# A change to a kernel

A Trainium2 kernel in raw Bass for eight cores. Each change is traced through the code before it is run; then its result is given, and at the end why.

## The inputs

The reference program's inputs, by name, type and shape, before any split over the cores:

~~~text
x: float32 [4, 256, 128]
ctx_768: float32 [4, 256, 96]
L0_xattn_ln1_g: float32 [128]
L0_xattn_ln1_b: float32 [128]
L0_xattn_ln2_g: float32 [128]
L0_xattn_ln2_b: float32 [128]
L0_xattn_ln3_g: float32 [128]
L0_xattn_ln3_b: float32 [128]
L0_xattn_sa_wq: float32 [128, 1024]
L0_xattn_sa_wk: float32 [128, 1024]
L0_xattn_sa_wv: float32 [128, 1024]
L0_xattn_sa_wo: float32 [1024, 128]
L0_xattn_sa_bo: float32 [128]
L0_xattn_ca_wq: float32 [128, 1024]
L0_xattn_ca_wk: float32 [96, 1024]
L0_xattn_ca_wv: float32 [96, 1024]
L0_xattn_ca_wo: float32 [1024, 128]
L0_xattn_ca_bo: float32 [128]
L0_xattn_ff_w1: float32 [128, 1024]
L0_xattn_ff_b1: float32 [1024]
L0_xattn_ff_w2: float32 [512, 128]
L0_xattn_ff_b2: float32 [128]
L1_xattn_ln1_g: float32 [128]
L1_xattn_ln1_b: float32 [128]
L1_xattn_ln2_g: float32 [128]
L1_xattn_ln2_b: float32 [128]
L1_xattn_ln3_g: float32 [128]
L1_xattn_ln3_b: float32 [128]
L1_xattn_sa_wq: float32 [128, 128]
L1_xattn_sa_bq: float32 [128]
L1_xattn_sa_wk: float32 [128, 128]
L1_xattn_sa_bk: float32 [128]
L1_xattn_sa_wv: float32 [128, 128]
L1_xattn_sa_bv: float32 [128]
L1_xattn_sa_wo: float32 [128, 128]
L1_xattn_sa_bo: float32 [128]
L1_xattn_ca_wq: float32 [128, 128]
L1_xattn_ca_bq: float32 [128]
L1_xattn_ca_wk: float32 [128, 96]
L1_xattn_ca_bk: float32 [128]
L1_xattn_ca_wv: float32 [128, 96]
L1_xattn_ca_bv: float32 [128]
L1_xattn_ca_wo: float32 [128, 128]
L1_xattn_ca_bo: float32 [128]
L1_xattn_mlp_w1: float32 [512, 128]
L1_xattn_mlp_b1: float32 [512]
L1_xattn_mlp_w2: float32 [128, 512]
L1_xattn_mlp_b2: float32 [128]
~~~

## The kernel

This version passes the check below. Parts that the changes do not touch are left out, as marked.

~~~python
from contextlib import ExitStack
import numpy as np
import concourse.bass as bass
from concourse import mybir
F32 = mybir.dt.float32
F32R = mybir.dt.float32r
ACT = mybir.ActivationFunctionType
ALU = mybir.AluOpType
AX = mybir.AxisListType
CORES = 8
P = 128
BATCHES, S, D, DC = 4, 256, 128, 96
OWN = S * BATCHES // CORES
HEADS = 16
HD0 = 64
SLOT = 32
DF = 512
TT = S // P
EPS = 1e-5
SCALE0, SCALE1 = 64 ** -0.5, 8 ** -0.5
UNITS = [(0, 0, 0), (0, 0, 1), (0, 1, 0), (0, 1, 1), (1, 0, 0), (1, 1, 0)]
BLOCKS = 8
LAST_GATE, LAST_UP = ("gate", 0, TT - 1), ("up", 0, TT - 1)
LN_G, LN_B = 0, 6
FF_B1 = 12
MLP_B1 = 20
MASK = 24
N_COLS = 26
ORDER = {
    "pe": """
        warm00 warm00 warm00 warm00 warm00 warm00 warm00 warm00 ln00 ctx10 warm00 ln01 v12 q00 k00 q01 S00 k01 S01 q02 v00 S02
        k02 S03 v01 T00 v02 q03 S04 k03 S05 k12 T01 T02 S06 v03 S07 T03 T04 k10 S10 PV00 T05 k11 S11 k13 PV01 S12 T06 S13 T07
        PV02 o00 S14 S15 T10 PV03 o01 S16 T11 T12 o02 o03 T13 PV10 v13 PV11 T14 ln10 v10 S17 q20 q21 T15 T16 o10 o11 PV12 S20
        T17 S21 o12 PV13 S22 S23 T20 o13 T21 v11 S24 S25 T22 PV20 ln11 S26 T23 S27 T24 q30 q31 PV21 T25 S30 S31 o20 PV22 S32 S33
        T26 T27 o21 o22 T30 S34 S35 T31 PV23 S36 T32 S37 T33 PV30 T34 T35 o23 PV31 T36 T37 PV32 o30 o31 PV33 ln20 o32 vbias00
        o33 gate00 up00 down00 ln21 warm00 gate01 up01 warm00 warm00 warm00 ln30 down01 k41 k40 q41 ln31 q40 k42 k43 S40 v41 v40
        S41 k50 S42 T40 S43 T41 k51 S44 v50 S45 T42 PV40 T43 S46 R40 vbias01 S47 T44 T45 R41 PV41 R42 T46 T47 PV42 R43 o40 PV43
        o41 o42 o43 warm00 warm00 warm00 warm00 ln40 q50 q51 S50 warm00 warm00 warm00 warm00 S51 S52 T50 S53 T51 R50 S54 T52
        PV50 S55 T53 R51 S56 T54 o50 PV51 S57 T55 o51 T56 R52 warm00 warm00 T57 PV52 warm00 R53 PV53 o52 o53 warm00 warm00
        warm00 warm00 warm00 ln50 up10 warm00 up11 warm00 down10
    """,
    "act": """
        wsplit00 ctx10 wsplit01 v12 wsplit02 q00 k00 q01 wsplit03 k01 S00 q02 S01 v00 k02 S02 v01 S03 v02 q03 k03 S04 k12 S05
        T01 v03 S06 T03 k10 S07 S10 T05 PV00 k11 k13 S11 PV01 S12 T07 S13 PV02 S14 PV03 T11 T13 PV10 v13 S15 S16 PV11 v10 S17
        q21 T15 q20 PV12 T17 S20 S21 PV13 S22 S23 v11 T21 S24 S25 PV20 S26 T23 q30 q31 S27 PV21 T25 S30 S31 PV22 S32 S33 T27 S34
        S35 PV23 T31 S36 T33 S37 PV30 T35 PV31 T37 PV32 PV33 gate00 gate01 k41 k40 q40 q41 k42 k43 v41 S40 S41 v40 k50 S42 S43
        k51 v50 S44 S45 R40 T43 S46 S47 R41 R42 T47 R43 q50 q51 S50 S51 S52 R50 S53 S54 T53 S55 R51 S56 S57 R52 T57 R53 up10
        up11
    """,
    "dve": """
        stat00 stat01 z00 wsplit00 z01 ln00 ctx10 ln01 wsplit01 q00 k00 q01 S00 k01 S01 N00 q02 N01 S02 k02 S03 N02 T00 N03 q03
        S04 k03 S05 N04 k12 T02 N05 S06 S07 scale10 N06 k10 S10 N07 N10 T04 scale11 S11 k11 k13 N11 S12 S13 N12 N13 T06 S14 S15
        N14 T10 T12 add00 S16 stat10 z10 N15 T14 ln10 N16 S17 N17 T16 q20 S20 S21 N20 N21 S22 q21 S23 N22 T20 add10 stat11 S24
        z11 N23 S25 T22 N24 S26 ln11 S27 T24 N25 N26 q30 q31 N27 S30 S31 S32 N30 N31 S33 T26 N32 T30 S34 N33 S35 N34 S36 N35 T32
        S37 N36 N37 T34 T36 add20 stat20 z20 ln20 vbias00 add30 stat21 z21 up00 ln21 down00 stat30 z30 up01 ln30 down01 stat31
        k41 z31 k40 ln31 q41 q40 k42 k43 S40 S41 R40 S42 T40 S43 k50 T41 R41 S44 S45 k51 T42 S46 R42 PV40 vbias01 S47 T44 T45
        R43 PV41 T46 PV42 PV43 add40 stat40 z40 ln40 q50 q51 S50 S51 S52 R50 T50 S53 T51 S54 R51 T52 S55 PV50 S56 T54 R52 PV51
        S57 T55 T56 R53 PV52 PV53 add50 stat50 z50 ln50 down10
    """,
# ... lines 60 to 65 left out
def orders():
    return {engine: [(word[:-2], int(word[-2]), int(word[-1])) for word in words.split()] for engine, words in ORDER.items()}
def splitter(j):
    return "dve" if j < 2 else "pool"
def copier(g):
    if g >= 4 * BLOCKS:
        return "act" if g % 4 == 3 else "dve"
    return "act" if g % 2 else "dve"
def normer(g):
    return "dve" if g >= 4 * BLOCKS - 2 else "pool"
def signals_of(task):
    kind, u, i = task
# ... lines 78 to 86 left out
        engine = copier(BLOCKS * u + i)
        return [("t_ready", "pe", 1), ("t_copied_" + engine, engine, 1)]
    if kind == "N":
        engine = normer(BLOCKS * u + i)
        return [("rd_ready", "dve", 1), ("normed_" + engine, engine, 1)]
    if kind in ("q", "k"):
        return [("side_ready", "pe", 1)] + ([("qk_hi", "act", 1), ("qk_lo", "dve", 1)] if u < 4 else [("qk1_low", "act", 1), ("qk1_ready", "dve", 1)])
    if kind == "S":
        return [("scores_ready", "pe", 1), ("max_done", "dve", 1), ("probs_ready", "act", 1)]
    if kind == "PV":
# ... lines 97 to 111 left out
def slots_of(task):
    kind, u, i = task
    half = i % 2
    return (2 * half, 2 * half + 1), S if (kind, u) == ("k", 5) else P
SIDE = ("ln", "ctx", "q", "k", "v", "vbias", "gate", "up", "down", "R")
def is_side(task):
    return task[0] in SIDE and task != LAST_GATE and not (task[0] == "q" and task[1] >= 4)
def release_of(task):
    kind, u, _ = task
    if kind in ("q", "k"):
        return "qk_lo" if u < 4 else "qk1_ready"
    if kind == "up":
        return "act0_ready" if u == 0 else "act1_ready"
    return {"ln": "h32_ready", "ctx": "c_hi_ready", "v": "v_ready", "vbias": "bias_ready", "gate": "gelu", "down": "x_ready", "R": "r_ready"}[kind]
class Counts:
    def __init__(self, order):
        self.at, self.total, self.bank, self.before = {}, {}, {}, {}
        for engine, tasks in order.items():
# ... lines 130 to 135 left out
        for n, task in enumerate(sides):
            self.bank[task] = n % 2
            self.before[task] = sides[n - 2] if n >= 2 else None
        for kind in ("PV", "o"):
# ... lines 140 to 142 left out
def block_task(kind, g):
    u, b = divmod(g, BLOCKS)
    return (kind, u, b // 2 if kind in ("PV", "R") else b)
def two_before(u, i):
    n = 4 * (u - 4) + i - 2
    return None if n < 0 else (4 + n // 4, n % 4)
def heads_of(u, b):
    return (4 * (b // 2) + b % 2, 4 * (b // 2) + 2 + b % 2) if u < 4 else (2 * b, 2 * b + 1)
def build(nc, x_in, ctx_in, wqk_sa, wq_ca, wk_ca, wv0_sa, wv0_ca, wo0, w1_0, w2_0,
          wqk1_sa, wq1_ca, wk1_ca, wv1_sa, wv1_ca, wo1, w1_1, w2_1, cols_in, qk_bias_in, rows_in, vcols_in, ident_in, out):
    order = orders()
    counts = Counts(order)
    with ExitStack() as ctx:
        def sb(name, shape, dt=F32):
            return ctx.enter_context(nc.sbuf_tensor(name, shape, dt))
# ... lines 158 to 164 left out
        wqk1_sas = sb("wqk1_sa_s", [P, 2, 512])
        wq1_cas, wk1_cas = sb("wq1_ca_s", [P, 512]), sb("wk1_ca_s", [DC, 512])
# ... lines 167 to 170 left out
        cols = sb("cols", [P, N_COLS])
        rows = sb("rows", [P, 6, D])
        vcols = sb("vcols", [P, 2, 4, P])
        ident = sb("ident", [P, P])
        half_neg = sb("half_neg", [P, TT])
        qk_bias = sb("qk_bias", [P, 2 * P + 2 * S])
        ones, unread = sb("ones", [P, P]), sb("unread", [P, 1])
        X = sb("x_res", [P, TT, D])
        stats, mv = sb("stats", [P, TT, 6]), sb("mv", [P, TT, 2])
# ... lines 180 to 184 left out
        C = sb("ctx_tokens", [P, TT, DC])
        c32 = sb("c32", [DC, S])
        c_hi, c_lo = sb("c_hi", [DC, S], F32R), sb("c_lo", [DC, S], F32R)
        q_hi, q_lo, k_hi, k_lo = ([sb(f"{x}_{part}{c}", [P, 8, S], F32R) for c in range(2)] for x in "qk" for part in ("hi", "lo"))
        V0 = [sb(f"v0_{c}", [P, TT, 1024]) for c in range(2)]
        q1 = q_lo[0][:, 4:6, :].rearrange("p a b -> p (a b)").rearrange("p (c q) -> p c q", c=4)
        k1 = [q_lo[0][:, 0:4, :], k_lo[0][:, 0:4, :]]
# ... lines 192 to 198 left out
        neg_max = sb("neg_max", [P, 4, 2])
        den, rd = sb("den", [P, 4, 2]), sb("rd", [P, 4, 2])
        rd_wide, r_rows = sb("rd_wide", [P, 2, 4, SLOT]), sb("r_rows", [P, 2, P])
        gate = sb("gate", [P, 4, P])
        hidden = sb("hidden", [P, 4, P])
        banks = [ctx.enter_context(nc.psum_tensor(f"bank{i}", [P, 512], F32)) for i in range(8)]
        score_bank = banks[0:2]
        t_bank = banks[2:4]
# ... lines 207 to 209 left out
        sem = lambda name: ctx.enter_context(nc.semaphore(name))
        side_ready, scores_ready, t_ready, pv_done, o_part = (
            sem("side_ready"), sem("scores_ready"), sem("t_ready"), sem("pv_done"), sem("o_part"))
# ... lines 213 to 217 left out
        q_scaled = sem("q_scaled")
        qk_hi, qk_lo, qk1_low, qk1_ready, v_ready = sem("qk_hi"), sem("qk_lo"), sem("qk1_low"), sem("qk1_ready"), sem("v_ready")
# ... lines 220 to 224 left out
        gelu, act0_ready, act1_ready = sem("gelu"), sem("act0_ready"), sem("act1_ready")
# ... lines 226 to 228 left out
            qk1_low, qk1_ready, v_ready, max_done, probs_ready, rd_ready, normed_pool, normed_dve, t_copied_act, t_copied_dve,
            o_copied, x_ready, bias_ready, gelu, act0_ready, act1_ready, q_scaled, rd_spread, r_ready, o_scaled)}
        assert set(counts.total) == set(sems)
        consts_set, ones_set, qk_bias_loaded = sem("consts_set"), sem("ones_set"), sem("qk_bias_loaded")
        x_loaded, consts_loaded, rows_loaded, ctx_loaded = sem("x_loaded"), sem("consts_loaded"), sem("rows_loaded"), sem("ctx_loaded")
        wqk_loaded = [sem(f"wqk_sa{j}_loaded") for j in range(4)]
        wk_ca_loaded, wk_ca_hi_loaded, wq_ca_loaded = sem("wk_ca_loaded"), sem("wk_ca_hi_loaded"), sem("wq_ca_loaded")
# ... lines 236 to 247 left out
        def full(t):
            return t[tuple(slice(None) for _ in t.shape)]
        def nth(signal, *task):
            return counts.at[signal.name, task]
        def x_update(n, tt):
            return ("down", 0, tt) if n == 3 else ("add", UNITS.index({1: (0, 0, tt), 2: (0, 1, tt), 4: (1, 0, 0), 5: (1, 1, 0)}[n]), 0)
        def h_of(n, tt):
            return (h_ff if n % 3 == 2 else h32)[:, tt * P:(tt + 1) * P]
        def t_copied(g):
            return sems["t_copied_" + copier(g)]
        def out_of_pv(u):
            return o_copied if u < 4 else o_scaled
        def bank_of(task):
            return side_bank[counts.bank[task]] if is_side(task) else t_bank[task[2]]
        def lows_of(task):
            w = len(slots_of(task)[0]) * slots_of(task)[1]
            return qk1_lows[:, counts.bank[task], 0:w] if is_side(task) else o_un[:, 4 + 2 * task[2]:6 + 2 * task[2], :].rearrange("p a b -> p (a b)")
        def w_lo_ready(j):
            return sems["w_lo_" + splitter(j)]
        def len_of(task):
            return 4 if task[1] >= 2 else 2
        def part_of(task, low):
            kind, u, i = task
            n = len_of(task)
            cross = int(u in (1, 2, 3))
            dst = ((q_hi, q_lo) if kind == "q" else (k_hi, k_lo))[low][cross]
            tokens = slice(0, S) if u < 2 else slice(UNITS[u][2] * P, (UNITS[u][2] + 1) * P)
            return dst[:, n * i:n * (i + 1), tokens]
        with nc.Block() as block:
            @block.sync
            def _(sp):
                sp.dma_start(X[:, :, :], x_in.rearrange("(t p) d -> p t d", p=P)).then_inc(x_loaded, 16)
                sp.dma_start(full(ident), ident_in).then_inc(consts_loaded, 16)
                sp.dma_start(C[:, :, :], ctx_in.rearrange("(t p) d -> p t d", p=P)).then_inc(ctx_loaded, 16)
                sp.dma_start(full(wv0[1]), wv0_ca).then_inc(w_loaded["wv0c"], 16)
                for j in range(1, 4):
                    sp.dma_start(wqk_f[:, j, :, :], wqk_sa[:, j, :, :]).then_inc(wqk_loaded[j], 16)
                sp.dma_start(full(wv0[0]), wv0_sa).then_inc(w_loaded["wv0"], 16)
                sp.dma_start(full(rows), rows_in).then_inc(rows_loaded, 16)
                sp.dma_start(wk_ca_f, wk_ca).then_inc(wk_ca_loaded, 16)
                sp.dma_start(full(wq_ca_s), wq_ca).then_inc(wq_ca_loaded, 16)
                for n in range(4):
                    sp.dma_start(qk_bias[SLOT * n:SLOT * n + 2, :], qk_bias_in[n, :, :]).then_inc(qk_bias_loaded, 16)
                for k in ("wo0", "kv1c", "vb", "ff0", "qkv1", "ff1"):
                    for dst, src in weights[k]:
                        sp.dma_start(full(dst), src).then_inc(w_loaded[k], 16)
                sp.wait_ge(x_ready, nth(x_ready, "down", 1, 0))
                sp.dma_start(out, X[:, 0, :]).then_inc(stored, 16)
                sp.wait_ge(stored, 16)
            @block.gpsimd
            def _(pool):
                nc.gpsimd.memset(half_neg[:, :], -0.5).then_inc(consts_set, 1)
                nc.gpsimd.memset(V1[0][:, :, :, :], 0.0).then_inc(consts_set, 1)
                pool.wait_ge(consts_set, 2)
                for task in order["pool"]:
                    kind, u, i = task
                    if kind == "stat":
                        pool.wait_ge(var_eps, nth(var_eps, *task))
                        nc.gpsimd.tensor_tensor(rstd[:, i:i + 1], ve[:, i:i + 1], half_neg[:, 0:1], ALU.pow).then_inc(rstd_ready, 1)
                        if (u, i) == (0, TT - 1):
                            pool.dma_start(full(wk_ca_hi), wk_ca).then_inc(wk_ca_hi_loaded, 16)
                    elif kind == "z":
                        pool.wait_ge(z_ready, nth(z_ready, *task))
                        if u == 0:
                            pool.wait_ge(rows_loaded, 16)
                        if u in (3, 4):
                            pool.wait_ge(bias_ready, nth(bias_ready, "vbias", 0, u - 3))
                        nc.gpsimd.tensor_tensor(X[:, i, :], X[:, i, :], rows[:, u, :], ALU.add).then_inc(x_bias, 1)
                    elif kind == "wsplit" and u == 0:
                        pool.wait_ge(w_hi_ready, nth(w_hi_ready, *task))
                        nc.gpsimd.tensor_tensor(wqk_lo[:, i, :, :], wqk_f[:, i, :, :], wqk_hi[:, i, :, :].bitcast(F32), ALU.subtract).then_inc(w_lo_pool, 1)
                    elif kind == "wsplit" and u == 1:
                        pool.wait_ge(wk_ca_loaded, 16)
                        pool.wait_ge(wk_ca_hi_loaded, 16)
                        cs = slice(i * 512, (i + 1) * 512)
                        nc.gpsimd.tensor_tensor(wk_ca_lo[:, cs], wk_ca_f[:, cs], wk_ca_hi[:, cs].bitcast(F32), ALU.subtract).then_inc(ca_lo_ready, 1)
                        if i == 1:
                            pool.wait_ge(ca_lo_ready, nth(ca_lo_ready, *task))
                            nc.gpsimd.memset(V1[1][:, :, :, :], 0.0).then_inc(consts_set, 1)
                    elif kind == "N":
                        g = BLOCKS * u + i
                        pool.wait_ge(rd_ready, nth(rd_ready, *task))
                        nc.gpsimd.tensor_tensor(probs[:, g % 4, :, :], probs[:, g % 4, :, :], rd[:, g % 4, :].unsqueeze(2).to_broadcast([P, 2, S]),
                                                ALU.mult).then_inc(normed_pool, 1)
                    elif kind == "R":
                        slot = (BLOCKS * u + 2 * i) % 4
                        pool.wait_ge(rd_ready, nth(rd_ready, *task))
                        if two_before(u, i):
                            pool.wait_ge(side_ready, nth(side_ready, "R", *two_before(u, i)))
                        nc.gpsimd.tensor_copy(rd_wide[:, i % 2, :, :], rd[:, slot:slot + 2, :].rearrange("p a b -> p (a b)").unsqueeze(2)
                                              .to_broadcast([P, 4, SLOT])).then_inc(rd_spread, 1)
            @block.tensor
            def _(pe):
                mm = nc.tensor.matmul
                def side(task):
                    before = counts.before[task]
                    if before is not None:
                        freed = sems[release_of(before)]
                        pe.wait_ge(freed, nth(freed, *before))
                    return side_bank[counts.bank[task]]
                def split_product(o, w_h, w_l, a_h, a_l):
                    mm(o, w_h, a_h, start=True, stop=False)
                    mm(o, w_h, a_l, start=False, stop=False)
                    return mm(o, w_l, a_h, start=False, stop=True)
                blocks_scored = 0
                for task in order["pe"]:
# ... lines 354 to 398 left out
                    elif kind in ("q", "k"):
                        b = side(task) if is_side(task) else bank_of(task)
                        n, tt, which = 3 + UNITS[u][1], i // 2, "qk".index(kind)
                        cs, w = slots_of(task)
                        row = SLOT * (2 * UNITS[u][1] + which)
                        if kind == "q":
                            pe.wait_ge(q_scaled, nth(q_scaled, "scale", 1, u - 4))
                            if (u, i) == (4, LAST_GATE[2]):
                                pe.wait_ge(gelu, nth(gelu, *LAST_GATE))
                            g = BLOCKS * u - 2 + i
                            pe.wait_ge(t_copied(g), nth(t_copied(g), *block_task("T", g)))
                        pe.wait_ge(qk_bias_loaded, 64)
                        half = cs[0] // 2
                        mm(b[:, 0:2 * w], qk_bias[row:row + 2, half * P:(half + 1) * P], qk_bias[row:row + 2, 2 * P + S - w:2 * P + S + w],
                           start=True, stop=False, tile_position=(row, 0))
                        if (kind, u) == ("k", 5):
                            pe.wait_ge(w_loaded["kv1c"], 16 * len(weights["kv1c"]))
                            pe.wait_ge(c32_ready, nth(c32_ready, "ctx", 1, 0))
                            weight, tokens = wk1_cas, c32[:, :]
                        else:
                            pe.wait_ge(w_loaded["qkv1"], 16 * len(weights["qkv1"]))
                            pe.wait_ge(h32_ready, nth(h32_ready, "ln", n, tt))
                            weight, tokens = wq1_cas if u == 5 else wqk1_sas[:, which, :], h_of(n, tt)
                        for j, c in enumerate(cs):
                            last = mm(b[:, j * w:(j + 1) * w], weight[:, c * P:(c + 1) * P], tokens, start=False, stop=(j == 1))
                        last.then_inc(side_ready, 1)
                    elif kind == "v" and u < 2:
                        b = side(task)
# ... lines 427 to 558 left out
                    elif kind == "down":
                        b = side(task)
                        w = (w2_0s, w2_1s)[u]
                        act_ready = (act0_ready, act1_ready)[u]
                        for k in range(4):
                            pe.wait_ge(act_ready, nth(act_ready, "up", 0, i) - 3 + k if u == 0 else nth(act_ready, "up", 1, k // 2) - 1 + k % 2)
                            last = mm(b[:, 0:D], hidden[:, k, :], w[:, k, :], start=(k == 0), stop=(k == 3))
                        last.then_inc(side_ready, 1)
            @block.scalar
            def _(act):
                act.dma_start(wqk_f[:, 0, :, :], wqk_sa[:, 0, :, :]).then_inc(wqk_loaded[0], 16)
                act.dma_start(full(cols), cols_in).then_inc(consts_loaded, 16)
                fn = nc.scalar.activation
                for task in order["act"]:
# ... lines 573 to 578 left out
                    elif kind == "ctx":
                        act.wait_ge(side_ready, nth(side_ready, *task))
                        fn(c32[:, :], b[0:DC, 0:S], ACT.Copy).then_inc(c32_ready, 1)
                        fn(c_hi[:, :], b[0:DC, 0:S], ACT.Copy).then_inc(c_hi_ready, 1)
                    elif kind in ("q", "k") and u < 4:
                        act.wait_ge(side_ready, nth(side_ready, *task))
                        fn(part_of(task, 0), b[:, :].rearrange("p (a c) -> p a c", a=len_of(task)), ACT.Copy, scale=SCALE0 if kind == "q" else 1.0)\
                            .then_inc(qk_hi, 1)
                    elif kind in ("q", "k"):
                        act.wait_ge(side_ready, nth(side_ready, *task))
                        which = "qk".index(kind)
                        if (kind, u) == ("q", 4):
                            act.wait_ge(o_part, nth(o_part, "o", 3, 3))
                        lows = lows_of(task)
                        fn(lows.bitcast(F32R), b[:, 0:lows.shape[1]], ACT.Copy, scale=cols[:, MASK + which:MASK + which + 1]).then_inc(qk1_low, 1)
                    elif kind == "v":
                        act.wait_ge(side_ready, nth(side_ready, *task))
                        if u < 2:
                            tt, half = i % 2, i // 2
                            fn(V0[u][:, tt, half * 512:(half + 1) * 512], b[:, :], ACT.Copy).then_inc(v_ready, 1)
                        else:
                            act.wait_ge(consts_set, 3)
                            tts = slice(i, i + 1) if u == 4 else slice(0, TT)
                            n = tts.stop - tts.start
                            fn(V1[u - 4][:, tts, :, 0:8], b[:, 0:n * P].rearrange("p (t h d) -> p t h d", t=n, d=8), ACT.Copy).then_inc(v_ready, 1)
                    elif kind == "S":
                        g = BLOCKS * u + i
# ... lines 606 to 622 left out
                    elif kind == "PV":
                        act.wait_ge(pv_done, nth(pv_done, *task))
                        if u >= 1:
                            act.wait_ge(o_part, nth(o_part, "o", u - 1, i))
                        fn(o_un[:, 2 * i:2 * i + 2, :].rearrange("p a b -> p (a b)"), pv_bank[:, 0:2 * P], ACT.Copy).then_inc(o_copied, 1)
                    elif kind == "R":
                        act.wait_ge(side_ready, nth(side_ready, *task))
                        if two_before(u, i):
                            act.wait_ge(o_scaled, nth(o_scaled, "PV", *two_before(u, i)))
                        fn(r_rows[:, i % 2, :], b[:, 0:P], ACT.Copy).then_inc(r_ready, 1)
                    elif kind == "gate":
                        act.wait_ge(side_ready, nth(side_ready, *task))
                        if i == 1:
                            act.wait_ge(act0_ready, nth(act0_ready, "up", 0, 0))
                        for c in range(4):
                            k = FF_B1 + 4 + c
                            fn(gate[:, c, :], b[:, c * P:(c + 1) * P], ACT.Gelu, bias=cols[:, k:k + 1]).then_inc(gelu, 1)
                        if i == 1:
                            act.wait_ge(ones_set, 1)
                            fn(unread[:, :], ones[:, 0:1], ACT.Exp)
                    elif kind == "up":
                        act.wait_ge(side_ready, nth(side_ready, *task))
                        for j in range(2):
                            c = 2 * i + j
                            fn(hidden[:, c, :], b[:, j * P:(j + 1) * P], ACT.Gelu, bias=cols[:, MLP_B1 + c:MLP_B1 + c + 1]).then_inc(act1_ready, 1)
            @block.vector
            def _(dve):
                tt_op = nc.vector.tensor_tensor
                nc.vector.memset(ones[:, :], 1.0).then_inc(ones_set, 1)
                for task in order["dve"]:
                    kind, u, i = task
# ... lines 654 to 671 left out
                    elif kind == "ln":
# ... lines 673 to 678 left out
                        if u == 0:
# ... lines 680 to 682 left out
                            dve.wait_ge(h_hi_ready, nth(h_hi_ready, *task))
                            tt_op(lo, h, hi.bitcast(F32), ALU.subtract).then_inc(h_lo_ready, 1)
                    elif kind == "ctx":
                        dve.wait_ge(c_hi_ready, nth(c_hi_ready, *task))
                        tt_op(c_lo[:, :], c32[:, :], c_hi[:, :].bitcast(F32), ALU.subtract).then_inc(c_lo_ready, 1)
                    elif kind in ("q", "k") and u < 4:
                        dve.wait_ge(qk_hi, nth(qk_hi, *task))
                        nc.vector.scalar_tensor_tensor(part_of(task, 1), b[:, :].rearrange("p (a c) -> p a c", a=len_of(task)),
                                                       SCALE0 if kind == "q" else 1.0, part_of(task, 0).bitcast(F32), ALU.mult, ALU.subtract)\
                            .then_inc(qk_lo, 1)
                    elif kind in ("q", "k"):
                        dve.wait_ge(qk1_low, nth(qk1_low, *task))
                        cs, w = slots_of(task)
                        first = i // 2 * P if u == 4 else 0
                        dst = q1[:, cs[0]:cs[1] + 1, :] if kind == "q" else k1[u - 4][:, cs[0]:cs[1] + 1, first:first + w]
                        per_tile = lambda x: x.rearrange("p (c q) -> p c q", c=len(cs))
                        tt_op(dst, per_tile(b[:, 0:len(cs) * w]), per_tile(lows_of(task)), ALU.subtract).then_inc(qk1_ready, 1)
                    elif kind == "S":
                        g = BLOCKS * u + i
                        dve.wait_ge(scores_ready, nth(scores_ready, *task))
                        scores = score_bank[g % 2][:, :].rearrange("p (a b) -> p a b", a=2)
                        nc.vector.tensor_reduce(neg_max[:, g % 4, :], scores, AX.X, ALU.max, negate=True).then_inc(max_done, 1)
                    elif kind == "N":
                        g = BLOCKS * u + i
                        dve.wait_ge(probs_ready, nth(probs_ready, "S", u, i))
                        nc.vector.reciprocal(rd[:, g % 4, :], den[:, g % 4, :]).then_inc(rd_ready, 1)
                        if normer(g) == "dve":
                            dve.wait_ge(rd_ready, nth(rd_ready, *task))
# ... lines 711 to 738 left out
                    elif kind == "down":
                        dve.wait_ge(x_bias, nth(x_bias, "z", 3 * u + 2, i))
                        dve.wait_ge(side_ready, nth(side_ready, *task))
                        tt_op(X[:, i, :], b[:, 0:D], X[:, i, :], ALU.add).then_inc(x_ready, 1)
                    elif kind == "vbias":
                        dve.wait_ge(side_ready, nth(side_ready, *task))
                        dve.wait_ge(rows_loaded, 16)
                        tt_op(rows[:, 3 + i, :], b[:, 0:D], rows[:, 3 + i, :], ALU.add).then_inc(bias_ready, 1)
                    elif kind == "scale":
                        dve.wait_ge(w_loaded["qkv1"], 16 * len(weights["qkv1"]))
                        dve.wait_ge(qk_bias_loaded, 64)
                        row = 2 * SLOT * i
                        for x in ((wqk1_sas[:, 0, :], wq1_cas[:, :])[i], qk_bias[row:row + 2, 0:2 * P]):
                            nc.vector.tensor_scalar(x, x, SCALE1, None, ALU.mult).then_inc(q_scaled, 1)
                    elif kind == "up":
                        for c in range(4):
                            dve.wait_ge(side_ready, nth(side_ready, *task) - (task == LAST_UP and c < 2))
                            dve.wait_ge(gelu, nth(gelu, "gate", 0, i) - 3 + c)
                            k = FF_B1 + c
                            o = pv_bank[:, (c - 2) * P:(c - 1) * P] if task == LAST_UP and c >= 2 else b[:, c * P:(c + 1) * P]
                            nc.vector.scalar_tensor_tensor(hidden[:, c, :], o, cols[:, k:k + 1], gate[:, c, :],
                                                           ALU.add, ALU.mult).then_inc(act0_ready, 1)
def arrange(i):
    f = lambda name: np.asarray(i[name])
    a = {}
    q, k = (f(f"L0_xattn_sa_w{c}").reshape(D, 4, 256) for c in "qk")
    a["wqk_sa"] = np.stack([q, k], 2)
    a["wq_ca"], a["wk_ca"] = f("L0_xattn_ca_wq"), f("L0_xattn_ca_wk")
    a["wv0_sa"], a["wv0_ca"] = f("L0_xattn_sa_wv"), f("L0_xattn_ca_wv")
    a["wo0"] = np.stack([f(f"L0_xattn_{k}_wo").reshape(8, P, D) for k in ("sa", "ca")]).transpose(2, 0, 1, 3)
    a["w1_0"] = f("L0_xattn_ff_w1")
    a["w2_0"] = f("L0_xattn_ff_w2").reshape(4, P, D).transpose(1, 0, 2)
    order = [4 * r + c for c in range(4) for r in range(4)]
    in_slots = (np.arange(4) < 3)[None, :, None, None]
    slots = lambda w: np.where(in_slots, w.reshape(HEADS, 1, 8, -1)[order], np.zeros(1, w.dtype)).reshape(512, -1)
    pad = lambda w: np.concatenate([w.reshape(HEADS, 8, -1), np.zeros((HEADS, SLOT - 8, w.shape[-1] if w.ndim > 1 else 1), w.dtype)], 1).reshape(512, -1)
    q, k = [f(f"L1_xattn_sa_w{c}") for c in "qk"]
    a["wqk1_sa"] = np.stack([slots(q).T, slots(k).T], 1)
    a["wq1_ca"], a["wk1_ca"] = slots(f("L1_xattn_ca_wq")).T, slots(f("L1_xattn_ca_wk")).T
    a["wv1_sa"], a["wv1_ca"] = f("L1_xattn_sa_wv").T, f("L1_xattn_ca_wv").T
    a["wo1"] = np.stack([pad(f(f"L1_xattn_{c}_wo").T).reshape(4, P, D) for c in ("sa", "ca")]).transpose(2, 0, 1, 3)
    a["w1_1"] = f("L1_xattn_mlp_w1").T
    a["w2_1"] = f("L1_xattn_mlp_w2").T.reshape(4, P, D).transpose(1, 0, 2)
    cols = np.zeros((P, N_COLS), np.float32)
    for layer in range(2):
        for n in range(3):
            cols[:, LN_G + layer * 3 + n] = f(f"L{layer}_xattn_ln{n + 1}_g")
            cols[:, LN_B + layer * 3 + n] = f(f"L{layer}_xattn_ln{n + 1}_b")
    cols[:, FF_B1:FF_B1 + 8] = f("L0_xattn_ff_b1").reshape(8, P).T
    cols[:, MLP_B1:MLP_B1 + 4] = f("L1_xattn_mlp_b1").reshape(4, P).T
    for wi, copy in enumerate((2, 1)):
        cols[np.repeat(np.arange(16) % 4 == copy, 8), MASK + wi] = 1
    a["cols"] = cols
    biases = np.stack([slots(f(f"L1_xattn_{c}_b{w}")).reshape(2, 2, P).transpose(1, 0, 2).reshape(2, 2 * P) for c in ("sa", "ca") for w in "qk"])
    a["qk_bias"] = np.concatenate([biases, np.broadcast_to(np.repeat(np.eye(2, dtype=biases.dtype), S, axis=1), (4, 2, 2 * S))], 2)
    row_names = [f"L0_xattn_{n}" for n in ("sa_bo", "ca_bo", "ff_b2")] + [f"L1_xattn_{n}" for n in ("sa_bo", "ca_bo", "mlp_b2")]
    a["rows"] = np.broadcast_to(np.stack([f(n) for n in row_names]), (P, 6, D))
    vb = np.stack([pad(f(f"L1_xattn_{c}_bv"))[:, 0].reshape(4, P) for c in ("sa", "ca")])
    a["vcols"] = np.broadcast_to(vb.transpose(2, 0, 1)[:, :, :, None], (P, 2, 4, P))
    a["ident"] = np.eye(P, dtype=np.float32)
    return a
def kernel(**inputs):
# ... lines 801 to 806 left out
    for core in range(CORES):
        s, half = divmod(core, halves)
# ... lines 809 to 811 left out
    args = [nc.dram_tensor(k, v.shape, mybir.dt.from_np(v.dtype), kind="ExternalInput").ap() for k, v in maps[0].items()]
    out = nc.dram_tensor("out", (OWN, D), F32, kind="ExternalOutput").ap()
# ... lines 814 to 817 left out
~~~

## The check

Each version is built for the chip and then run in the instruction-level simulator with its race detector on. The run must end, and the outputs must be finite and agree with the reference within bounds. A version can fail by a data race, a semaphore race, a deadlock, NaN or inf, wrong values, a read of memory that it has not written, or a refusal by the build. The simulator fills memory that was never written with NaN and refuses most reads of bytes that still belong to an earlier tile.

## Change 1, to the kernel above

~~~diff
--- before.py
+++ after.py
@@ -25,7 +25,8 @@
 FF_B1 = 12
 MLP_B1 = 20
 MASK = 24
-N_COLS = 26
+QK_BIAS = 26
+N_COLS = 58
 ORDER = {
     "pe": """
         warm00 warm00 warm00 warm00 warm00 warm00 warm00 warm00 ln00 ctx10 warm00 ln01 v12 q00 k00 q01 S00 k01 S01 q02 v00 S02
@@ -33,8 +34,8 @@
         PV02 o00 S14 S15 T10 PV03 o01 S16 T11 T12 o02 o03 T13 PV10 v13 PV11 T14 ln10 v10 S17 q20 q21 T15 T16 o10 o11 PV12 S20
         T17 S21 o12 PV13 S22 S23 T20 o13 T21 v11 S24 S25 T22 PV20 ln11 S26 T23 S27 T24 q30 q31 PV21 T25 S30 S31 o20 PV22 S32 S33
         T26 T27 o21 o22 T30 S34 S35 T31 PV23 S36 T32 S37 T33 PV30 T34 T35 o23 PV31 T36 T37 PV32 o30 o31 PV33 ln20 o32 vbias00
-        o33 gate00 up00 down00 ln21 warm00 gate01 up01 warm00 warm00 warm00 ln30 down01 k41 k40 q41 ln31 q40 k42 k43 S40 v41 v40
-        S41 k50 S42 T40 S43 T41 k51 S44 v50 S45 T42 PV40 T43 S46 R40 vbias01 S47 T44 T45 R41 PV41 R42 T46 T47 PV42 R43 o40 PV43
+        o33 gate00 up00 ln21 gate01 up01 down00 k50 down01 k51 ln30 v50 k41 k40 vbias01 ln31 q41 q40 k42 k43 S40 v41 v40
+        S41 S42 T40 S43 T41 S44 S45 T42 PV40 T43 S46 R40 S47 T44 T45 R41 PV41 R42 T46 T47 PV42 R43 o40 PV43
         o41 o42 o43 warm00 warm00 warm00 warm00 ln40 q50 q51 S50 warm00 warm00 warm00 warm00 S51 S52 T50 S53 T51 R50 S54 T52
         PV50 S55 T53 R51 S56 T54 o50 PV51 S57 T55 o51 T56 R52 warm00 warm00 T57 PV52 warm00 R53 PV53 o52 o53 warm00 warm00
         warm00 warm00 warm00 ln50 up10 warm00 up11 warm00 down10
@@ -43,8 +44,8 @@
         wsplit00 ctx10 wsplit01 v12 wsplit02 q00 k00 q01 wsplit03 k01 S00 q02 S01 v00 k02 S02 v01 S03 v02 q03 k03 S04 k12 S05
         T01 v03 S06 T03 k10 S07 S10 T05 PV00 k11 k13 S11 PV01 S12 T07 S13 PV02 S14 PV03 T11 T13 PV10 v13 S15 S16 PV11 v10 S17
         q21 T15 q20 PV12 T17 S20 S21 PV13 S22 S23 v11 T21 S24 S25 PV20 S26 T23 q30 q31 S27 PV21 T25 S30 S31 PV22 S32 S33 T27 S34
-        S35 PV23 T31 S36 T33 S37 PV30 T35 PV31 T37 PV32 PV33 gate00 gate01 k41 k40 q40 q41 k42 k43 v41 S40 S41 v40 k50 S42 S43
-        k51 v50 S44 S45 R40 T43 S46 S47 R41 R42 T47 R43 q50 q51 S50 S51 S52 R50 S53 S54 T53 S55 R51 S56 S57 R52 T57 R53 up10
+        S35 PV23 T31 S36 T33 S37 PV30 T35 PV31 T37 PV32 PV33 gate00 gate01 k50 k51 v50 k41 k40 q41 q40 k42 k43 v41 S40 S41 v40 S42 S43
+        S44 S45 R40 T43 S46 S47 R41 R42 T47 R43 q50 q51 S50 S51 S52 R50 S53 S54 T53 S55 R51 S56 S57 R52 T57 R53 up10
         up11
     """,
     "dve": """
@@ -52,8 +53,8 @@
         S04 k03 S05 N04 k12 T02 N05 S06 S07 scale10 N06 k10 S10 N07 N10 T04 scale11 S11 k11 k13 N11 S12 S13 N12 N13 T06 S14 S15
         N14 T10 T12 add00 S16 stat10 z10 N15 T14 ln10 N16 S17 N17 T16 q20 S20 S21 N20 N21 S22 q21 S23 N22 T20 add10 stat11 S24
         z11 N23 S25 T22 N24 S26 ln11 S27 T24 N25 N26 q30 q31 N27 S30 S31 S32 N30 N31 S33 T26 N32 T30 S34 N33 S35 N34 S36 N35 T32
-        S37 N36 N37 T34 T36 add20 stat20 z20 ln20 vbias00 add30 stat21 z21 up00 ln21 down00 stat30 z30 up01 ln30 down01 stat31
-        k41 z31 k40 ln31 q41 q40 k42 k43 S40 S41 R40 S42 T40 S43 k50 T41 R41 S44 S45 k51 T42 S46 R42 PV40 vbias01 S47 T44 T45
+        S37 N36 N37 T34 T36 add20 stat20 z20 ln20 vbias00 add30 stat21 z21 ln21 up00 up01 down00 stat30 z30 k50 down01 stat31 ln30 z31 k51
+        k41 k40 vbias01 ln31 q41 q40 k42 k43 S40 S41 R40 S42 T40 S43 T41 R41 S44 S45 T42 S46 R42 PV40 S47 T44 T45
         R43 PV41 T46 PV42 PV43 add40 stat40 z40 ln40 q50 q51 S50 S51 S52 R50 T50 S53 T51 S54 R51 T52 S55 PV50 S56 T54 R52 PV51
         S57 T55 T56 R53 PV52 PV53 add50 stat50 z50 ln50 down10
     """,
@@ -90,7 +91,7 @@
         engine = normer(BLOCKS * u + i)
         return [("rd_ready", "dve", 1), ("normed_" + engine, engine, 1)]
     if kind in ("q", "k"):
-        return [("side_ready", "pe", 1)] + ([("qk_hi", "act", 1), ("qk_lo", "dve", 1)] if u < 4 else [("qk1_low", "act", 1), ("qk1_ready", "dve", 1)])
+        return [("side_ready", "pe", 1)] + ([("qk_hi", "act", 1), ("qk_lo", "dve", 1)] if u < 4 else [("qk1_low", "act", 2), ("qk1_ready", "dve", 1)])
     if kind == "S":
         return [("scores_ready", "pe", 1), ("max_done", "dve", 1), ("probs_ready", "act", 1)]
     if kind == "PV":
@@ -149,7 +150,7 @@
 def heads_of(u, b):
     return (4 * (b // 2) + b % 2, 4 * (b // 2) + 2 + b % 2) if u < 4 else (2 * b, 2 * b + 1)
 def build(nc, x_in, ctx_in, wqk_sa, wq_ca, wk_ca, wv0_sa, wv0_ca, wo0, w1_0, w2_0,
-          wqk1_sa, wq1_ca, wk1_ca, wv1_sa, wv1_ca, wo1, w1_1, w2_1, cols_in, qk_bias_in, rows_in, vcols_in, ident_in, out):
+          wqk1_sa, wq1_ca, wk1_ca, wv1_sa, wv1_ca, wo1, w1_1, w2_1, cols_in, rows_in, vcols_in, ident_in, out):
     order = orders()
     counts = Counts(order)
     with ExitStack() as ctx:
@@ -173,7 +174,6 @@
         vcols = sb("vcols", [P, 2, 4, P])
         ident = sb("ident", [P, P])
         half_neg = sb("half_neg", [P, TT])
-        qk_bias = sb("qk_bias", [P, 2 * P + 2 * S])
         ones, unread = sb("ones", [P, P]), sb("unread", [P, 1])
         X = sb("x_res", [P, TT, D])
         stats, mv = sb("stats", [P, TT, 6]), sb("mv", [P, TT, 2])
@@ -199,8 +199,8 @@
         neg_max = sb("neg_max", [P, 4, 2])
         den, rd = sb("den", [P, 4, 2]), sb("rd", [P, 4, 2])
         rd_wide, r_rows = sb("rd_wide", [P, 2, 4, SLOT]), sb("r_rows", [P, 2, P])
-        gate = sb("gate", [P, 4, P])
-        hidden = sb("hidden", [P, 4, P])
+        gate = sb("gate", [P, TT, 4, P])
+        hidden = sb("hidden", [P, TT, 4, P])
         banks = [ctx.enter_context(nc.psum_tensor(f"bank{i}", [P, 512], F32)) for i in range(8)]
         score_bank = banks[0:2]
         t_bank = banks[2:4]
@@ -229,7 +229,7 @@
             qk1_low, qk1_ready, v_ready, max_done, probs_ready, rd_ready, normed_pool, normed_dve, t_copied_act, t_copied_dve,
             o_copied, x_ready, bias_ready, gelu, act0_ready, act1_ready, q_scaled, rd_spread, r_ready, o_scaled)}
         assert set(counts.total) == set(sems)
-        consts_set, ones_set, qk_bias_loaded = sem("consts_set"), sem("ones_set"), sem("qk_bias_loaded")
+        consts_set, ones_set = sem("consts_set"), sem("ones_set")
         x_loaded, consts_loaded, rows_loaded, ctx_loaded = sem("x_loaded"), sem("consts_loaded"), sem("rows_loaded"), sem("ctx_loaded")
         wqk_loaded = [sem(f"wqk_sa{j}_loaded") for j in range(4)]
         wk_ca_loaded, wk_ca_hi_loaded, wq_ca_loaded = sem("wk_ca_loaded"), sem("wk_ca_hi_loaded"), sem("wq_ca_loaded")
@@ -262,6 +262,10 @@
         def lows_of(task):
             w = len(slots_of(task)[0]) * slots_of(task)[1]
             return qk1_lows[:, counts.bank[task], 0:w] if is_side(task) else o_un[:, 4 + 2 * task[2]:6 + 2 * task[2], :].rearrange("p a b -> p (a b)")
+        def bias_of(task, c, masked):
+            kind, u, _ = task
+            k = QK_BIAS + 16 * UNITS[u][1] + 8 * "qk".index(kind) + 4 * masked + c
+            return cols[:, k:k + 1]
         def w_lo_ready(j):
             return sems["w_lo_" + splitter(j)]
         def len_of(task):
@@ -286,8 +290,6 @@
                 sp.dma_start(full(rows), rows_in).then_inc(rows_loaded, 16)
                 sp.dma_start(wk_ca_f, wk_ca).then_inc(wk_ca_loaded, 16)
                 sp.dma_start(full(wq_ca_s), wq_ca).then_inc(wq_ca_loaded, 16)
-                for n in range(4):
-                    sp.dma_start(qk_bias[SLOT * n:SLOT * n + 2, :], qk_bias_in[n, :, :]).then_inc(qk_bias_loaded, 16)
                 for k in ("wo0", "kv1c", "vb", "ff0", "qkv1", "ff1"):
                     for dst, src in weights[k]:
                         sp.dma_start(full(dst), src).then_inc(w_loaded[k], 16)
@@ -400,17 +402,12 @@
                         b = side(task) if is_side(task) else bank_of(task)
                         n, tt, which = 3 + UNITS[u][1], i // 2, "qk".index(kind)
                         cs, w = slots_of(task)
-                        row = SLOT * (2 * UNITS[u][1] + which)
                         if kind == "q":
                             pe.wait_ge(q_scaled, nth(q_scaled, "scale", 1, u - 4))
                             if (u, i) == (4, LAST_GATE[2]):
                                 pe.wait_ge(gelu, nth(gelu, *LAST_GATE))
                             g = BLOCKS * u - 2 + i
                             pe.wait_ge(t_copied(g), nth(t_copied(g), *block_task("T", g)))
-                        pe.wait_ge(qk_bias_loaded, 64)
-                        half = cs[0] // 2
-                        mm(b[:, 0:2 * w], qk_bias[row:row + 2, half * P:(half + 1) * P], qk_bias[row:row + 2, 2 * P + S - w:2 * P + S + w],
-                           start=True, stop=False, tile_position=(row, 0))
                         if (kind, u) == ("k", 5):
                             pe.wait_ge(w_loaded["kv1c"], 16 * len(weights["kv1c"]))
                             pe.wait_ge(c32_ready, nth(c32_ready, "ctx", 1, 0))
@@ -420,7 +417,7 @@
                             pe.wait_ge(h32_ready, nth(h32_ready, "ln", n, tt))
                             weight, tokens = wq1_cas if u == 5 else wqk1_sas[:, which, :], h_of(n, tt)
                         for j, c in enumerate(cs):
-                            last = mm(b[:, j * w:(j + 1) * w], weight[:, c * P:(c + 1) * P], tokens, start=False, stop=(j == 1))
+                            last = mm(b[:, j * w:(j + 1) * w], weight[:, c * P:(c + 1) * P], tokens, start=True, stop=True)
                         last.then_inc(side_ready, 1)
                     elif kind == "v" and u < 2:
                         b = side(task)
@@ -562,7 +559,7 @@
                         act_ready = (act0_ready, act1_ready)[u]
                         for k in range(4):
                             pe.wait_ge(act_ready, nth(act_ready, "up", 0, i) - 3 + k if u == 0 else nth(act_ready, "up", 1, k // 2) - 1 + k % 2)
-                            last = mm(b[:, 0:D], hidden[:, k, :], w[:, k, :], start=(k == 0), stop=(k == 3))
+                            last = mm(b[:, 0:D], hidden[:, i, k, :], w[:, k, :], start=(k == 0), stop=(k == 3))
                         last.then_inc(side_ready, 1)
             @block.scalar
             def _(act):
@@ -589,8 +586,13 @@
                         which = "qk".index(kind)
                         if (kind, u) == ("q", 4):
                             act.wait_ge(o_part, nth(o_part, "o", 3, 3))
-                        lows = lows_of(task)
-                        fn(lows.bitcast(F32R), b[:, 0:lows.shape[1]], ACT.Copy, scale=cols[:, MASK + which:MASK + which + 1]).then_inc(qk1_low, 1)
+                        act.wait_ge(consts_loaded, 32)
+                        if kind == "q":
+                            act.wait_ge(q_scaled, nth(q_scaled, "scale", 1, u - 4))
+                        lows, (cs, w) = lows_of(task).bitcast(F32R), slots_of(task)
+                        for j, c in enumerate(cs):
+                            fn(lows[:, j * w:(j + 1) * w], b[:, j * w:(j + 1) * w], ACT.Identity, scale=cols[:, MASK + which:MASK + which + 1],
+                               bias=bias_of(task, c, 1)).then_inc(qk1_low, 1)
                     elif kind == "v":
                         act.wait_ge(side_ready, nth(side_ready, *task))
                         if u < 2:
@@ -632,11 +634,9 @@
                         fn(r_rows[:, i % 2, :], b[:, 0:P], ACT.Copy).then_inc(r_ready, 1)
                     elif kind == "gate":
                         act.wait_ge(side_ready, nth(side_ready, *task))
-                        if i == 1:
-                            act.wait_ge(act0_ready, nth(act0_ready, "up", 0, 0))
                         for c in range(4):
                             k = FF_B1 + 4 + c
-                            fn(gate[:, c, :], b[:, c * P:(c + 1) * P], ACT.Gelu, bias=cols[:, k:k + 1]).then_inc(gelu, 1)
+                            fn(gate[:, i, c, :], b[:, c * P:(c + 1) * P], ACT.Gelu, bias=cols[:, k:k + 1]).then_inc(gelu, 1)
                         if i == 1:
                             act.wait_ge(ones_set, 1)
                             fn(unread[:, :], ones[:, 0:1], ACT.Exp)
@@ -644,7 +644,7 @@
                         act.wait_ge(side_ready, nth(side_ready, *task))
                         for j in range(2):
                             c = 2 * i + j
-                            fn(hidden[:, c, :], b[:, j * P:(j + 1) * P], ACT.Gelu, bias=cols[:, MLP_B1 + c:MLP_B1 + c + 1]).then_inc(act1_ready, 1)
+                            fn(hidden[:, 0, c, :], b[:, j * P:(j + 1) * P], ACT.Gelu, bias=cols[:, MLP_B1 + c:MLP_B1 + c + 1]).then_inc(act1_ready, 1)
             @block.vector
             def _(dve):
                 tt_op = nc.vector.tensor_tensor
@@ -691,12 +691,14 @@
                                                        SCALE0 if kind == "q" else 1.0, part_of(task, 0).bitcast(F32), ALU.mult, ALU.subtract)\
                             .then_inc(qk_lo, 1)
                     elif kind in ("q", "k"):
-                        dve.wait_ge(qk1_low, nth(qk1_low, *task))
                         cs, w = slots_of(task)
                         first = i // 2 * P if u == 4 else 0
-                        dst = q1[:, cs[0]:cs[1] + 1, :] if kind == "q" else k1[u - 4][:, cs[0]:cs[1] + 1, first:first + w]
-                        per_tile = lambda x: x.rearrange("p (c q) -> p c q", c=len(cs))
-                        tt_op(dst, per_tile(b[:, 0:len(cs) * w]), per_tile(lows_of(task)), ALU.subtract).then_inc(qk1_ready, 1)
+                        for j, c in enumerate(cs):
+                            dst = q1[:, c, :] if kind == "q" else k1[u - 4][:, c, first:first + w]
+                            dve.wait_ge(qk1_low, nth(qk1_low, *task) - 1 + j)
+                            last = nc.vector.scalar_tensor_tensor(dst, b[:, j * w:(j + 1) * w], bias_of(task, c, 0),
+                                                                  lows_of(task)[:, j * w:(j + 1) * w], ALU.add, ALU.subtract)
+                        last.then_inc(qk1_ready, 1)
                     elif kind == "S":
                         g = BLOCKS * u + i
                         dve.wait_ge(scores_ready, nth(scores_ready, *task))
@@ -746,9 +748,9 @@
                         tt_op(rows[:, 3 + i, :], b[:, 0:D], rows[:, 3 + i, :], ALU.add).then_inc(bias_ready, 1)
                     elif kind == "scale":
                         dve.wait_ge(w_loaded["qkv1"], 16 * len(weights["qkv1"]))
-                        dve.wait_ge(qk_bias_loaded, 64)
-                        row = 2 * SLOT * i
-                        for x in ((wqk1_sas[:, 0, :], wq1_cas[:, :])[i], qk_bias[row:row + 2, 0:2 * P]):
+                        dve.wait_ge(consts_loaded, 32)
+                        k = QK_BIAS + 16 * i
+                        for x in ((wqk1_sas[:, 0, :], wq1_cas[:, :])[i], cols[:, k:k + 8]):
                             nc.vector.tensor_scalar(x, x, SCALE1, None, ALU.mult).then_inc(q_scaled, 1)
                     elif kind == "up":
                         for c in range(4):
@@ -756,7 +758,7 @@
                             dve.wait_ge(gelu, nth(gelu, "gate", 0, i) - 3 + c)
                             k = FF_B1 + c
                             o = pv_bank[:, (c - 2) * P:(c - 1) * P] if task == LAST_UP and c >= 2 else b[:, c * P:(c + 1) * P]
-                            nc.vector.scalar_tensor_tensor(hidden[:, c, :], o, cols[:, k:k + 1], gate[:, c, :],
+                            nc.vector.scalar_tensor_tensor(hidden[:, i, c, :], o, cols[:, k:k + 1], gate[:, i, c, :],
                                                            ALU.add, ALU.mult).then_inc(act0_ready, 1)
 def arrange(i):
     f = lambda name: np.asarray(i[name])
@@ -788,9 +790,12 @@
     cols[:, MLP_B1:MLP_B1 + 4] = f("L1_xattn_mlp_b1").reshape(4, P).T
     for wi, copy in enumerate((2, 1)):
         cols[np.repeat(np.arange(16) % 4 == copy, 8), MASK + wi] = 1
+    for n, (c, w) in enumerate((c, w) for c in ("sa", "ca") for w in "qk"):
+        bias = slots(f(f"L1_xattn_{c}_b{w}")).reshape(4, P).T
+        k = QK_BIAS + 8 * n
+        cols[:, k:k + 4] = bias
+        cols[:, k + 4:k + 8] = np.where(cols[:, MASK + n % 2:MASK + n % 2 + 1] == 1, bias, np.zeros_like(bias))
     a["cols"] = cols
-    biases = np.stack([slots(f(f"L1_xattn_{c}_b{w}")).reshape(2, 2, P).transpose(1, 0, 2).reshape(2, 2 * P) for c in ("sa", "ca") for w in "qk"])
-    a["qk_bias"] = np.concatenate([biases, np.broadcast_to(np.repeat(np.eye(2, dtype=biases.dtype), S, axis=1), (4, 2, 2 * S))], 2)
     row_names = [f"L0_xattn_{n}" for n in ("sa_bo", "ca_bo", "ff_b2")] + [f"L1_xattn_{n}" for n in ("sa_bo", "ca_bo", "mlp_b2")]
     a["rows"] = np.broadcast_to(np.stack([f(n) for n in row_names]), (P, 6, D))
     vb = np.stack([pad(f(f"L1_xattn_{c}_bv"))[:, 0].reshape(4, P) for c in ("sa", "ca")])
~~~

### Trace

1. Hunks in order.
- `N_COLS` goes from 26 to 58, with `QK_BIAS = 26`.
- PE, ACT and DVE orders: k50, k51, v50 and vbias01 move earlier, several warms go, and ln21 moves ahead of up00 on DVE.
- `signals_of`: `qk1_low` now counts 2 per task.
- `qk_bias`, its DRAM argument, its four DMAs and `qk_bias_loaded` are removed.
- `gate` and `hidden` gain a TT dimension.
- `bias_of` is new.
- PE q/k: the bias matmul goes, and both products use `start=True, stop=True`.
- PE down reads `hidden[:, i, k, :]`.
- ACT q/k becomes two Identity calls with bias. ACT gate loses its `act0_ready` wait. ACT up writes `hidden[:, 0, c, :]`.
- DVE q/k becomes two `scalar_tensor_tensor` calls with one increment. DVE scale works on `cols[:, k:k + 8]`. DVE up uses index i.
- `arrange` fills the bias columns.

2. Could the new orders deadlock? The PE side tasks from gate00 to v40 are: gate00, up00, ln21, up01, down00, k50, down01, k51, ln30, v50, k41, k40, vbias01, ln31, k42, k43, v41, v40. gate01, q41 and q40 are not side tasks.
- ln21 needs gate00's gelu, and ACT runs gate00 first. DVE ln21 follows z21, so it has its input. gate01 then has h for tile 1.
- up01 needs up00's `act0_ready`. DVE runs ln21, up00, up01, which works.
- k50 needs up01. down01 needs down00's `x_ready`. k51 needs k50's `qk1_ready`, and DVE has k50 before down01.

3. Continuing down the same list:
- ln30 needs down01, which comes before ln30 on DVE.
- v50 needs k51. DVE reaches it through ln30 and z31, and neither needs v50.
- k41 needs ln30. k40 needs v50, and ACT has v50 after k51. vbias01 needs k41. ln31 needs k40. k42 needs vbias01. v41 needs k42.
- ACT and DVE both run k41, k40, q41, q40.

The pool order is left out, but the relative order of DVE's stat and z tasks is unchanged. No cycle appears.

4. Do the `gate` and `hidden` changes leave a write-after-read hazard? gate01 writes `gate[:, 1, c, :]` while up00 reads `gate[:, 0, c, :]`, so the removed `act0_ready` wait guarded nothing that remains. up01 writes `hidden[:, 1]`, apart from down00's reads. Layer 1 writes `hidden[:, 0]`, and down10 reads i=0. ACT up10 follows PE's up10 `side_ready`, which follows down00 in PE order. Closed.

5. Are the bias columns right?
- In `arrange`, n=0..3 are sa q, sa k, ca q, ca k at 26, 34, 42, 50. The last column is 57, inside 58. `bias_of` gives 26 + 16·layer + 8·which + 4·masked + c, the same addresses.
- `scale` i=0 multiplies columns 26..33 and i=1 multiplies 42..49. These are the two q groups, masked and unmasked.
- It increments `q_scaled` twice as before. ACT q waits for that count, and DVE q follows ACT through `qk1_low`. `wait_ge(consts_loaded, 32)` covers both DMAs, cols and ident.

6. Do the two `start=True` products lose data? For k50, w=256, so they write `b[:, 0:256]` and `b[:, 256:512]`. The second start clears written-bits over the bank but not the data, as the Trainium skill's PSUM page states. Each region is one complete product, so nothing needs to accumulate. The weight has 96 rows and `c32` has 96 rows. The values hold.

7. Is the arithmetic right? ACT gives low = mask·b + masked bias, rounded to F32R. DVE gives (b + bias) − low. Where the mask is 0, low is 0 and the result is b + bias. Where it is 1, the result is the remainder. The operands are one PSUM tensor, one SBUF tensor and a `[P, 1]` scalar, all starting at partition 0. Legal.

8. Are the destinations of the early k50 free? `k1[1]` lies in `k_lo[0]`. `part_of` uses index 0 only for u=0, and S07 is long past. k50 writes slots 0 and 1, k51 slots 2 and 3. The declaration of `qk1_lows` is left out.

9. How are ACT and DVE ordered within one q/k task? ACT issues
`fn(lows[:, j * w:(j + 1) * w], b[:, j * w:(j + 1) * w], ACT.Identity, ...).then_inc(qk1_low, 1)` for j=0, 1.
DVE runs `dve.wait_ge(qk1_low, nth(qk1_low, *task) - 1 + j)`, then reads `b[:, j * w:(j + 1) * w]`.

k50 is the first qk1 task on ACT, so its nth is 2:
- DVE j=0 waits for 1, which ACT's j=0 call supplies.
- ACT's j=1 call has no wait on DVE and may be reading `b[:, 256:512]` at that moment.
- DVE j=0 then reads `b[:, 0:256]`.

The SBUF bytes are disjoint and `lows` is ordered per half. However, b is one 2 KiB bank and both reads span the same 128 partitions.

10. Does anything else hold them apart? For k51, nth is 4: DVE j=0 starts at 3 while ACT j=1 is what produces 4. For q40 in `t_bank[0]`, w=128, and columns 0..127 and 128..255 are again one bank. DVE j=1 waits for the full count and is safe; j=0 never is. The old code waited for the whole task's `qk1_low` after ACT's single read, so the two engines took turns on the bank. The Trainium skill's PSUM page counts a ScalarE read with a VectorE read in one bank × quadrant as a collision, even at disjoint columns. This is an unordered PSUM bank conflict.

11. Does one `qk1_ready` increment on the second DVE instruction suffice? VectorE is a strict FIFO, and the next op waits for the pipe to empty, so the bank release after the last op covers the first. This is weaker than step 9 in any case.

12. Space: `gate` and `hidden` add 4096 bytes, `cols` adds 128 and `qk_bias` gives back 3072. Net growth is 1152 bytes per partition. The total cannot be formed from the printed lines.

13. Weighing. Orders, counts, bias layout and values hold. The one fault found is steps 9 and 10: ACT's second read and DVE's first read of the same bank, unordered in every layer-1 q/k task, first at k50. Both instructions become ready as soon as ACT's first call ends, so overlap is the expected schedule. The forecast is a PSUM bank conflict reported as a data race. The remaining doubt is whether the detector counts a pair of reads.

Verdict before the run: it fails with a data race (chance of passing: 27 in 100).

### Result

The version failed with a data race.

~~~text
PsumBankConflict: PSUM bank conflict (core 0): DVE READ(bank6) and the earlier Activation READ(bank6) both use PSUM bank 6, partitions 0-31, and nothing orders them: the earlier instruction is Activation instruction #139 and engine DVE is only synchronized with Activation instructions through #138.
Prior Instruction I-2013 : ACT Activation out=[dt.float32r@qk1_lows_set+256:[[1024, 128], [1, 256]]] in=[dt.float32@bank6_set+256:[[512, 128], [1, 256]], dt.float32@cols_set+55:[[58, 128], [1, 1]], dt.float32@cols_set+25:[[58, 128], [1, 1]], 0] func=ActivationFunctionType.Identity  update:S[qk1_low]++1
Current Instruction I-2533 : DVE TensorScalarPtr wait:S[qk1_low]>=1 out=[dt.float32r@k_lo0_set:[[2048, 128], [1, 256]]] in=[dt.float32@bank6_set:[[512, 128], [1, 256]], dt.float32@cols_set+50:[[58, 128], [1, 1]], dt.float32@qk1_lows_set:[[1024, 128], [1, 256]]] op0=AluOpType.add reverse0=False op1=AluOpType.subtract reverse1=False apply_transpose=False is_tensor_scalar_addr=False is_scalar_tensor_tensor=True is_tensor_tensor_scan=False negate_second_output=False 
~~~

## Trying a fix

Steps 9 and 10 found it. DVE I-2533 waits for `qk1_low` at 1, Activation #138, and reads bank 6; #139, I-2013, still reads bank6+256. DVE must wait for the task's full count; one wait ahead of its loop serves every q/k task of layer 1.

~~~diff
--- before.py
+++ after.py
@@ -694,7 +694,7 @@
                         cs, w = slots_of(task)
                         first = i // 2 * P if u == 4 else 0
+                        dve.wait_ge(qk1_low, nth(qk1_low, *task))
                         for j, c in enumerate(cs):
                             dst = q1[:, c, :] if kind == "q" else k1[u - 4][:, c, first:first + w]
-                            dve.wait_ge(qk1_low, nth(qk1_low, *task) - 1 + j)
                             last = nc.vector.scalar_tensor_tensor(dst, b[:, j * w:(j + 1) * w], bias_of(task, c, 0),
                                                                   lows_of(task)[:, j * w:(j + 1) * w], ALU.add, ALU.subtract)
~~~

For k50 the wait is now for 2, so both Activation reads of bank 6 end before DVE's first. ACT's second call waits for nothing from DVE, so no deadlock arises, and no total or byte count changes. PE still reuses the bank only after `qk1_ready`. The remaining risk is a second fault in the moved tasks, where the pool order and several waits are left out, or in the first DVE instruction, which has no increment of its own. Chance of passing: 80 in 100.

The patched version passed the check.

The run confirms the cause, the order of the moved tasks and the single `qk1_ready` increment under this check; it was not run on a chip. The patch cures the fault and gives up the overlap of DVE's first half with ACT's second. The forecast's "PE still reuses the bank only after `qk1_ready`" is printed for side tasks; q40 and later q tasks use `t_bank`, whose next writer's wait is left out, so that was a guess.

## Why change 1 failed

The deciding rule is the one that step 10 takes from the PSUM page: ScalarE and VectorE may not access one bank × quadrant at once, even for two reads of disjoint columns. Before the change, a single ACT call and a wait for the task's whole count protected these lines. A chip is exposed too: that page records `PSUM_COLLISION`, status 1004 and mostly wrong data for colliding readers.

The trace in hindsight. The trace's forecast was right, and by the reported cause. Step 9 decided it, and step 10 supplied the rule and recounted k51 as 3 against 4, which holds.

Step 11 is false where it says "the next op waits for the pipe to empty": the Trainium skill's VectorE page adds that a next op not held starts earlier, and k50's two DVE ops keep the same start quadrants. The strict queue is what remains. The patched version keeps that single increment and passes.

The failing result settles step 13's doubt: the detector counts a pair of reads. Step 3 rested on the left-out pool order and step 8 on the left-out `qk1_lows`; the patched version keeps both. Step 12's 1152 bytes recounts.

Step 5 misnames a factor. `bias_of` multiplies 16 by `UNITS[u][1]`, which picks self- or cross-attention (0 for u=4, 1 for u=5), not the layer, which is 1 for both. The addresses it lists are right. Step 8 stops at S07, but by `UNITS` unit 1 is tile 1 of the same self-attention, so S17 should be the later reader of `k_lo[0]`; it too comes before k50.

To carry over. When one ScalarE read of a PSUM bank is split into several with an increment each, check that the VectorE reader waits for the last of them, since disjoint columns and two reads still conflict within one bank × quadrant.
